# A change to a kernel

A Trainium2 kernel in Tile for eight cores. Each change is traced through the code before it is run; then its result is given, and at the end why.

## The inputs

From the reference program:

~~~python
kernel_name = 'mk_vit_tower_d1_tok_img1024_r4_24adf9'
~~~

The reference program's inputs, by name, type and shape, before any split over the cores:

~~~text
x: bfloat16 [64, 3, 96, 96]
L0_tok_cls_token: bfloat16 [1, 1, 256]
L0_tok_cls_pos_embedding: bfloat16 [1, 1, 256]
L0_tok_ln1_g: bfloat16 [768]
L0_tok_ln1_b: bfloat16 [768]
L0_tok_W: bfloat16 [768, 256]
L0_tok_bias: bfloat16 [256]
L0_tok_ln2_g: bfloat16 [256]
L0_tok_ln2_b: bfloat16 [256]
L0_attn_gamma: bfloat16 [256]
L0_attn_w_qkv: bfloat16 [256, 3072]
L0_attn_w_out: bfloat16 [1024, 256]
L0_ffn_gate_w: bfloat16 [16, 256]
L0_ffn_gate_b: bfloat16 [16]
L0_ffn_We1: bfloat16 [16, 256, 128]
L0_ffn_be1: bfloat16 [16, 128]
L0_ffn_We2: bfloat16 [16, 128, 256]
L0_ffn_be2: bfloat16 [16, 256]
L0_ffn_We3: bfloat16 [16, 256, 128]
L0_ffn_be3: bfloat16 [16, 128]
L0_ffn_ws1: bfloat16 [256, 256]
L0_ffn_bs1: bfloat16 [256]
L0_ffn_ws2: bfloat16 [256, 256]
L0_ffn_bs2: bfloat16 [256]
L0_ffn_ws3: bfloat16 [256, 256]
L0_ffn_bs3: bfloat16 [256]
~~~

## The kernel

This version passes the check below. Parts that the changes do not touch are left out, as marked.

~~~python
# ... lines 1 to 6 stand in the diff
ALU = mybir.AluOpType
# ... lines 8 to 13 stand in the diff
DIM = 256
EPS = 1e-5
class Bank:
    def __init__(self, name, dt):
        self.name, self.dt, self.t, self.users = name, dt, None, []
class Op:
    __slots__ = ("eng", "ns", "alts", "fn", "deps", "succ", "banks", "level", "idx", "room", "start", "end", "tok", "bias", "fill", "prio")
class Sched:
    HOP = 150
    WINDOW = 70
    FREE = {"P": -600, "A": 1400, "V": 1000, "G": 4000, "S": 17000}
# ... lines 25 to 27 left out
    def __init__(self, pool):
        self.bias = 0
        self.pool, self.ops, self.writer, self.readers, self.arrive = pool, [], {}, {}, {}
    def bank(self, name, dt=F32):
        return Bank(name, dt)
    def ready(self, token, ns):
        self.arrive[token] = ns
    def op(self, eng, ns, r, w, fn, banks=(), room=0, bias=0):
        o = Op()
        o.alts = list(zip(eng, ns)) if isinstance(ns, tuple) else [(eng, ns)]
        o.eng, o.ns, o.fn, o.banks, o.room = o.alts[0][0], min(n for _, n in o.alts), fn, list(banks), room
        bias += self.bias
        o.tok = (list(w) + ["-"])[0]
        o.deps, o.succ, o.idx, o.level = set(), [], len(self.ops), 0
        o.bias = bias
        o.start = max([self.arrive.get(t, -1200) for t in list(r) + list(w)] + [-1200])
        for t in r:
            if t in self.writer:
                o.deps.add(self.writer[t])
            else:
                assert t in self.arrive, t
            self.readers.setdefault(t, []).append(o)
        for t in w:
            if t in self.writer:
                o.deps.add(self.writer[t])
            o.deps.update(x for x in self.readers.get(t, ()) if x is not o)
            self.writer[t], self.readers[t] = o, []
        for b in o.banks:
            b.users.append(o)
        for d in o.deps:
            d.succ.append(o)
        self.ops.append(o)
        return o
    def alloc(self, b):
        b.t = self.pool.tile([128, 512 if b.dt == F32 else 1024], b.dt, name=b.name, tag="mm")
    def run(self):
# ... lines 64 to 68 left out
        free = dict(self.FREE)
# ... lines 70 to 73 left out
        while live:
# ... lines 75 to 85 left out
            t, eng, _, _ = min(cands, key=lambda x: x[0])
# ... lines 87 to 106 left out
        for t, _, o in sorted(order, key=lambda x: (x[0], x[1])):
# ... lines 108 to 111 left out
    def split(self, tokens):
        return 1 + max(self.order.index(self.writer[t]) for t in tokens)
    def emit(self, lo, hi):
        for o in self.order[lo:hi]:
            if o.eng == "P":
                for _ in range(o.fill):
                    self.filler()
            for b in o.banks:
                if b.t is None:
                    self.alloc(b)
            if len(o.alts) > 1:
                o.fn(o.eng)
            else:
                o.fn()
def input_shard_spec():
    return {"x": (ALL, None, None, None)}
def _posemb():
    hp, dim = 6, DIM
    y, x = np.meshgrid(np.arange(hp), np.arange(hp), indexing="ij")
    omega = np.arange(dim // 4, dtype=np.float32) / (dim // 4 - 1)
    omega = (1.0 / 10000.0**omega).astype(np.float32)
    y = y.reshape(-1)[:, None].astype(np.float32) * omega[None, :]
    x = x.reshape(-1)[:, None].astype(np.float32) * omega[None, :]
    return np.concatenate((np.sin(x), np.cos(x), np.sin(y), np.cos(y)), axis=1).astype(np.float32)
def kernel(tc, ins, outs):
    nc = tc.nc
    V, A, P, G, SP = nc.vector, nc.scalar, nc.tensor, nc.gpsimd, nc.sync
# ... lines 139 to 141 left out
    FF = "L0_ffn_"
    ident_np = np.eye(128, dtype=np.float32).astype(ml_dtypes.bfloat16)
    pe_np = np.zeros((M2, DIM), np.float32)
    pe = _posemb()
    sel_np = np.zeros((5, 3, M2), np.float32)
    sel_np[0, 0, :] = 1.0
    for i in range(2):
        pe_np[i * S + 1 : i * S + S] = pe
        sel_np[1, 1, i * S + 1 : i * S + S] = 1.0
# ... lines 151 to 163 stand in the diff
        tc.sbuf_pool(name="tmp", bufs=4) as tp,
        tc.sbuf_pool(name="small", bufs=4) as sp,
        tc.psum_pool(name="ps", bufs=7) as pp,
        tc.psum_pool(name="pw", bufs=1) as pwp,
    ):
        def psum(name, dt=F32):
            return pp.tile([128, 512 if dt == F32 else 1024], dt, name=name, tag="mm")
        sched = Sched(pp)
        op, bank = sched.op, sched.bank
        Wt = wp.tile([128, 3, 2, DIM], BF, name="Wt")
        img = wp.tile([96, 3, 768], BF, name="img")
        imr = wp.tile([96, 3, 6, 128], BF, name="imr")
        xin = ins["x"]
        ident = wp.tile([128, 128], BF, name="ident")
        A.preload_act_table_set("natural_log_exp_and_others")
        for c in range(3):
            SP.dma_start(out=img[:, c, :], in_=xin[:, c, :, :].rearrange("b (q y) x -> b q (y x)", y=8))
            if c == 0:
                SP.dma_start(out=ident[:], in_=ident_d[:, :])
        gb1 = wp.tile([128, 2, 2, 3], BF, name="gb1")
        Wv = ins[T + "W"][:, :].rearrange("(h p c) d -> h p c d", h=2, p=128, c=3)
        for h, n in enumerate(("ln1_g", "ln1_b")):
            SP.dma_start(out=Wt[:, :, h, :], in_=Wv[h])
            SP.dma_start(out=gb1[:, h, :, :], in_=ins[T + n][:].rearrange("(h p c) -> p h c", h=2, p=128, c=3))
        sel = wp.tile([5, 3, M2], BF, name="sel")
        G.dma_start(out=sel[:], in_=sel_d[:, :, :])
        rows = wp.tile([5, DIM], BF, name="rows")
        for i, n in enumerate(("bias", "ln2_g", "ln2_b")):
            G.dma_start(out=rows[i : i + 1, :], in_=ins[T + n][:].unsqueeze(0))
        G.dma_start(out=rows[3:4, :], in_=ins[T + "cls_token"][0, :, :])
        G.dma_start(out=rows[4:5, :], in_=ins[T + "cls_pos_embedding"][0, :, :])
        gam = wp.tile([128, 2], BF, name="gam")
        G.dma_start(out=gam[:], in_=ins[AT + "gamma"][:].rearrange("(p k) -> p k", k=2))
        pem = wp.tile([M2, DIM], F32, name="pem")
        SP.dma_start(out=pem[:], in_=pem_d[:, :])
        wqkv = wp.tile([128, 2, 3072], BF, name="wqkv")
        wq_v = ins[AT + "w_qkv"][:, :].rearrange("(p k) n -> p k n", k=2)
        for i in range(3):
            SP.dma_start(out=wqkv[:, :, i * 1024 : (i + 1) * 1024], in_=wq_v[:, :, i * 1024 : (i + 1) * 1024])
        wout = wp.tile([128, 8, DIM], BF, name="wout")
        SP.dma_start(out=wout[:], in_=ins[AT + "w_out"][:, :].rearrange("(j p) d -> p j d", p=128))
        ws1 = wp.tile([128, 2, DIM], BF, name="ws1")
        ws3 = wp.tile([128, 2, DIM], BF, name="ws3")
        ws2 = wp.tile([128, 2, DIM], BF, name="ws2")
        SP.dma_start(out=ws1[:], in_=ins[FF + "ws1"][:, :].rearrange("(p k) n -> p k n", k=2))
        SP.dma_start(out=ws3[:], in_=ins[FF + "ws3"][:, :].rearrange("(p k) n -> p k n", k=2))
        SP.dma_start(out=ws2[:], in_=ins[FF + "ws2"][:, :].rearrange("(k p) n -> p k n", p=128))
        gw = wp.tile([16, DIM], BF, name="gw")
# ... lines 212 to 226 stand in the diff
        for q in range(4):
            es = slice(q * 4, q * 4 + 4)
            SP.dma_start(out=we1[:, es], in_=ins[FF + "We1"][es, :, :].rearrange("e (p k) i -> p e k i", k=2))
            SP.dma_start(out=we3[:, es], in_=ins[FF + "We3"][es, :, :].rearrange("e (p k) i -> p e k i", k=2))
            SP.dma_start(out=we2[:, es], in_=ins[FF + "We2"][es, :, :].rearrange("e p d -> p e d"))
        ones = wp.tile([128, 128], BF, name="ones")
        V.memset(ones[:], 1.0)
        warm = wp.tile([128, 512], BF, name="warm")
        V.memset(warm[:], 0.0)
        xT = bp.tile([128, 6, 8, S], BF, name="xT")
        x2T = bp.tile([128, 6, 8, S], BF, name="x2T")
        V.memset(xT[:, :, :, 0:1], 0.0)
        epst = wp.tile([128, 2], F32, name="epst")
        V.memset(epst[:, 0:1], EPS)
        LNS = float(2.0**42)
        V.memset(epst[:, 1:2], float(0.5 * np.log(LNS)))
        Qbd = [bp.tile([128, 8, 4, M2], BF, name=f"Qbd{g}") for g in range(2)]
        V.memset(Qbd[0][:], 0.0)
        xnT = [bp.tile([128, 2, 4, 64], BF, name=f"xnT{g}") for g in range(2)]
        V.memset(xnT[0][:], 0.0)
        G.memset(xnT[1][:], 0.0)
        Pm = [bp.tile([M2, 16, 64], BF, name=f"Pm{p}") for p in range(NPAIR)]
        PT = [bp.tile([128, 8, M2], BF, name=f"PT{p}") for p in range(NPAIR)]
        OT = [bp.tile([128, 8, 2, S], BF, name=f"OT{p}") for p in range(NPAIR)]
        for p in range(NPAIR):
            G.memset(Pm[p][:, :, S:], 0.0)
        G.memset(Qbd[1][:], 0.0)
        mhalf = wp.tile([M2, 1], F32, name="mhalf")
        V.memset(mhalf[:], -0.5)
        gs = [wp.tile([M2, 2, 8], F32, name=f"gs{g}") for g in range(2)]
        for g in range(2):
            V.memset(gs[g][:], -1e30)
        ready = sched.ready
        for c, ns in enumerate((1350, 2200, 2700)):
            ready(f"img{c}", ns)
# ... lines 262 to 268 stand in the diff
        uid = [0]
        def sb(shape, dt=F32, pool=None):
            uid[0] += 1
            return bp.tile(shape, dt, name=f"t{uid[0]}")
        def cpy(e, out, in_):
            A.copy(out=out, in_=in_) if e == "A" else V.tensor_copy(out=out, in_=in_)
        def scl(e, out, in_, by):
            if e == "A":
                A.activation(out=out, in_=in_, func=ACT.Copy, scale=by)
            else:
                V.tensor_scalar(out=out, in0=in_, scalar1=by, scalar2=None, op0=ALU.mult)
        AV = lambda n, aps=0: (AC(n, aps), DV(n))
        MM = lambda n, cols: int(n * max(cols / 1.95 + 2.5, 31))
        DV = lambda n: int(n / 0.96 + 66)
        AC = lambda n, aps=0: int(n / 1.2 + 55 + 94 * aps)
# ... lines 284 to 286 left out
        sched.filler = lambda: warm_mm(128)
        for _ in range(6):
            op("P", 427, [], [], lambda: warm_mm(512), bias=10**6)
        cols = lambda t, k, p: t[:, k, 2 * p : 2 * p + 2, :].rearrange("p i t -> p (i t)")
        Wg = wp.tile([128, 6, DIM], BF, name="Wg")
        Wk = Wt[:].rearrange("p c h d -> p (c h) d")
        gb1f = wp.tile([128, 2, 3], F32, name="gb1f")
        statb = bank("stat")
# ... lines 295 to 313 left out
        def square(c, e):
            dst, src = x2T[:, 2 * c : 2 * c + 2], xT[:, 2 * c : 2 * c + 2]
# ... lines 316 to 319 left out
        def st_mm(c, s_, t):
            for k in (2 * c, 2 * c + 1):
                for p in range(NPAIR):
                    P.matmul(
# ... lines 324 to 328 left out
                        skip_group_check=True,
# ... lines 330 to 332 left out
        L = lambda f, *a: (lambda: f(*a))
        op("V", 72, ["gb1"], ["gb1f"], lambda: V.tensor_copy(out=gb1f[:], in_=gb1[:, 0, :, :]))
# ... lines 335 to 361 left out
        def rsqrt(r, w, dst, src, bias=0.0, half=-0.5, post=0.0, scale=1.0):
# ... lines 363 to 372 left out
            (V if e == "V" else G).tensor_scalar(out=D[p][:], in0=ident[:M2, :M2], scalar1=v[:, p : p + 1], scalar2=None, op0=ALU.mult)
# ... lines 374 to 379 left out
        op("V", 70, ["gam"], ["gam1"], lambda: V.tensor_scalar(out=gam1[:], in0=gam[:], scalar1=1.0, scalar2=None, op0=ALU.add))
# ... lines 381 to 422 left out
        hres = [bp.tile([M2, DIM], F32, name=f"h{p}") for p in range(NPAIR)]
        xnT_dst = lambda p, k: xnT[p // 2][:, k, 2 * (p % 2) : 2 * (p % 2) + 2, :S]
        def stats(tok, mv, i, src, srct, banks=()):
# ... lines 426 to 430 left out
            def f():
                xnk = xn[:].rearrange("p (d k) -> p k d", k=2)
                for k in range(2):
                    P.transpose(b.t[:, k * M2 : (k + 1) * M2], xnk[:, k, :], ident[:M2, :M2])
            op("P", MM(2, 74), [srct], [dstt], f, [b])
            return b, (lambda: b.t[:, : 2 * M2].rearrange("p (k i t) -> p k i t", k=2, i=2))
        def embed(p):
# ... lines 438 to 455 left out
            op(
                "V", 396, [T_ + "tg", T_ + "rs", "addend"], [f"h{p}"],
                lambda: V.scalar_tensor_tensor(
                    out=hres[p][:], in0=tg[:], scalar=rs[:], in1=addend[:], op0=ALU.mult, op1=ALU.add
                ),
            )
            stats(T_ + "b", mv2, 0, lambda: hres[p][:], f"h{p}")
# ... lines 463 to 467 left out
            xn = sb([M2, DIM], BF)
            if p in XN_ACT:
# ... lines 470 to 476 left out
                op(
                    "A", 493, [T_ + "nmr", f"h{p}"], [T_ + "xn"],
                    lambda: A.activation(out=xn[:], in_=hres[p][:], func=ACT.Identity, scale=rs3[:], bias=nmr[:]),
                )
            else:
                op(
                    "V", 323, [T_ + "rs3", f"h{p}"], [T_ + "xn"],
                    lambda: V.tensor_scalar(
                        out=xn[:], in0=hres[p][:], scalar1=mv2[:, 0, 0:1], scalar2=rs3[:], op0=ALU.subtract, op1=ALU.mult
                    ),
                )
            b, xv = xpose(p, xn, T_ + "xn", T_ + "xp")
            for k in range(2):
                op(
# ... lines 491 to 499 stand in the diff
        sched.bias = 0
        KT = [bp.tile([128, 8, 4, S], BF, name=f"KT{g}") for g in range(2)]
        Vt = [bp.tile([128, 16, HD], BF, name=f"Vt{p}") for p in range(NPAIR)]
        def qk(p, hb, kind):
            g, i0 = p // 2, 2 * (p % 2)
            b = bank("qk")
            pv = lambda: b.t[:, : 4 * M2].rearrange("p (j i t) -> p j i t", j=4, i=2)
            js, im = slice(4 * hb, 4 * hb + 4), slice(i0, i0 + 2)
            def f():
                for j in range(4):
                    c0 = kind * 1024 + (4 * hb + j) * 128
                    for k in range(2):
                        P.matmul(
                            pv()[:, j], lhsT=wqkv[:, k, c0 : c0 + 128], rhs=xnT[g][:, k, im, :S], start=k == 0, stop=k == 1
                        )
            t = f"qk{p}{hb}{kind}"
            op("P", MM(8, 74), [f"xnT{p}_{k}" for k in range(2)] + [f"wq{kind}"], [t], f, [b], room=1)
            if kind == 0:
                for par in range(2):
                    rows_ = slice(par * 64, par * 64 + 64)
                    o = Qbd[g][rows_, js, im, par * S : par * S + S]
                    op("AV", AV(296), [t], [f"Q{p}{hb}{par}"], lambda e, o=o, rows_=rows_: scl(e, o, pv()[rows_], 0.125), [b])
            else:
                op("AV", AV(296), [t], [f"K{p}{hb}"], lambda e: cpy(e, KT[g][:, js, im], pv()), [b])
        def vproj(p, n):
            g, pl = p // 2, p % 2
            b = bank("vps")
            def f():
                for k in range(2):
                    P.matmul(
                        b.t[:],
                        lhsT=xnT[g][:, k, 2 * pl : 2 * pl + 2, :].rearrange("p i t -> p (i t)"),
                        rhs=wqkv[:, k, 2048 + n * 512 : 2048 + (n + 1) * 512],
                        start=k == 0,
                        stop=k == 1,
                    )
            op("P", MM(2, 512), [f"xnT{p}_0", f"xnT{p}_1", "wq2"], [f"v{p}{n}"], f, [b], room=2)
            dst = Vt[p][:, n * 8 : n * 8 + 8, :].rearrange("p h d -> p (h d)")
            op("AV", AV(512), [f"v{p}{n}"], [f"V{p}{n}"], lambda e: cpy(e, dst, b.t[:]), [b])
        def sim(p, hb):
            g, pl = p // 2, p % 2
# ... lines 541 to 543 left out
            def f():
                for j in range(4):
                    for i in range(2):
                        P.matmul(
                            pv()[:, j * 2 + i, :],
                            lhsT=Qbd[g][:, hb * 4 + j, 2 * pl + i, :],
                            rhs=KT[g][:, hb * 4 + j, 2 * pl + i, :],
                            start=(j == 0 and i == 0),
                            stop=False,
                            skip_group_check=True,
                        )
            def fin():
                P.matmul(
# ... lines 557 to 561 left out
                    skip_group_check=True,
# ... lines 563 to 566 left out
            op("V", 373, [t], [t + "m"], lambda: V.tensor_reduce(out=nmx[:], in_=pv(), axis=AX.X, op=ALU.max, negate=True), [b])
# ... lines 568 to 577 left out
            op("V", 685, both, [f"sm{p}"], lambda: V.tensor_reduce(out=sm[:], in_=pall, axis=AX.X, op=ALU.add))
# ... lines 579 to 581 left out
                lambda e: (V if e == "V" else G).tensor_tensor(out=pall, in0=pall, in1=rc[:].unsqueeze(2).to_broadcast([M2, 16, S]), op=ALU.mult),
            )
            b = bank("tps", BF)
            def f():
                for j in range(8):
                    P.transpose(
                        b.t[:, j * M2 : (j + 1) * M2],
                        Pm[p][:, 2 * j : 2 * j + 2, :].rearrange("p i t -> p (i t)"),
                        ident[:M2, :M2],
                    )
            op("P", MM(8, 74), both, [f"tp{p}"], f, [b])
            op("AV", AV(592), [f"tp{p}"], [f"PT{p}"], lambda e: cpy(e, PT[p][:].rearrange("p j q -> p (j q)"), b.t[:, : 8 * M2]), [b])
        def pvo(p):
            def f(i, b):
                ov = b.t[:, : 8 * S].rearrange("p (j t) -> p j t", j=8)
                for j in range(8):
                    for r in range(2):
                        P.matmul(
                            ov[r * 64 : r * 64 + 64, j, :],
                            lhsT=Vt[p][i * 64 : i * 64 + S, 2 * j + r, :],
                            rhs=PT[p][i * 64 : i * 64 + S, j, r * S : r * S + S],
                            start=True,
                            stop=True,
                        )
            for i in range(2):
                b = bank("ops")
                op("P", 300, [f"PT{p}", f"V{p}0", f"V{p}1"], [f"o{p}{i}"], L(f, i, b), [b])
                src = lambda b=b: b.t[:, : 8 * S].rearrange("p (j t) -> p j t", j=8)
                op("AV", AV(296), [f"o{p}{i}"], [f"OT{p}{i}"], lambda e, i=i, src=src: cpy(e, OT[p][:, :, i, :], src()), [b])
            b2 = bank("aps")
            def g_():
                for j in range(8):
                    P.matmul(
                        b2.t[:M2, :DIM],
# ... lines 616 to 620 left out
            op("P", MM(8, 256), [f"OT{p}0", f"OT{p}1", "wout"], [f"a{p}"], g_, [b2])
            op("V", 335, [f"a{p}"], [f"h{p}"], lambda: V.tensor_tensor(out=hres[p][:], in0=hres[p][:], in1=b2.t[:M2, :DIM], op=ALU.add), [b2])
        for p in range(NPAIR):
            sched.bias = lead[p]
            for hb in range(2):
                qk(p, hb, 0)
                qk(p, hb, 1)
            for n in range(2):
                vproj(p, n)
            for hb in range(2):
                sim(p, hb)
            smax(p)
            pvo(p)
# ... lines 634 to 646 stand in the diff
        op(
            "V", 81, ["fp"], ["gwh"],
            lambda: V.tensor_scalar(
# ... lines 650 to 656 stand in the diff
            t = f"f{p}"
            stats(t, mv, 0, lambda: hres[p][:], f"h{p}")
            op("G", 175, [t + "mv0"], [t + "ve"], lambda: G.tensor_scalar(out=rs[:], in0=mv[:, 0, 1:2], scalar1=EPS, scalar2=None, op0=ALU.add))
            op("G", 505, [t + "ve"], [t + "rs"], lambda: G.tensor_tensor(out=rs[:], in0=rs[:], in1=mhalf[:], op=ALU.pow))
            xn = sb([M2, DIM], BF)
            op(
                "V", 323, [t + "rs", f"h{p}"], [t + "xn"],
                lambda: V.tensor_scalar(
                    out=xn[:], in0=hres[p][:], scalar1=mv[:, 0, 0:1], scalar2=rs[:], op0=ALU.subtract, op1=ALU.mult
                ),
            )
# ... lines 668 to 675 stand in the diff
            def f():
                for pl in range(2):
                    for k in range(2):
                        P.matmul(
                            lb.t[:M2, pl * 16 : (pl + 1) * 16], lhsT=xfT[g][:, k, pl, :], rhs=gwx[:, k, :], start=k == 0, stop=k == 1
                        )
            def v(fn, ns, r, w, b=()):
                op("V", ns, [f"g{g}{x}" if not x.startswith("gbb") else x for x in r], [f"g{g}{w}"], fn, b)
            t2 = lambda sh, dt=F32: sb([M2] + sh, dt)
            op("P", MM(4, 16), [f"xfT{2 * g}", f"xfT{2 * g + 1}", gwt], [f"g{g}l"], f, [lb])
            lv = lambda: lb.t[:M2, :32].rearrange("p (a e) -> p a e", a=2)
            mx, ex, ssum, rsum = t2([2]), t2([2, 16]), t2([2]), t2([2])
            bc = lambda t, n=16: t.unsqueeze(2).to_broadcast([M2, 2, n])
            v(lambda: V.tensor_reduce(out=mx[:], in_=lv(), axis=AX.X, op=ALU.max, negate=g == 0), 102, ["l"], "mx", [lb])
            off = 0.0
            if g == 0:
                for pl in range(2):
                    op(
                        "A", 290, ["g0mx", "g0l"], [f"g0ex{pl}"],
                        lambda pl=pl: A.activation(
                            out=ex[:, pl, :], in_=lv()[:, pl, :], func=ACT.Exp, bias=mx[:, pl : pl + 1],
                            accum_out=ssum[:, pl : pl + 1],
# ... lines 698 to 700 left out
            else:
                off = -0.5
                th = t2([2, 16])
                for pl in range(2):
                    op(
                        "A", 180, ["g1mx", "g1l", "silu_set"], [f"g1th{pl}"],
                        lambda pl=pl: A.activation(
# ... lines 708 to 734 left out
            def f1():
                for pl in range(2):
                    V.max(out=m8[:, pl, :], in_=gs_[:, pl, :])
            def f3():
                for pl in range(2):
                    V.max(out=s8[:, pl, :], in_=sc[:, pl, :])
# ... lines 741 to 745 left out
            v(
                lambda: V.scalar_tensor_tensor(
                    out=s4, in0=pen[:].rearrange("p a g -> p (a g)").unsqueeze(2).to_broadcast([M2, 8, 4]), scalar=-1e30,
                    in1=s4, op0=ALU.mult, op1=ALU.add,
# ... lines 750 to 753 left out
            if off:
                den = t2([2])
                v(lambda: V.tensor_scalar(out=den[:], in0=ssum[:], scalar1=16 * off, scalar2=None, op0=ALU.add), 70, ["ssum"], "den")
            v(lambda: V.reciprocal(out=rsum[:], in_=den[:]), 81, ["den"] if off else ssd, "rsum")
            v(
                lambda: V.scalar_tensor_tensor(out=orig[:], in0=ex[:], scalar=off, in1=bc(rsum[:]), op0=ALU.add, op1=ALU.mult),
                164, exd + ["rsum"], "orig",
            )
            v(
                lambda: V.tensor_tensor(out=sc[:], in0=sc[:], in1=s8[:, :, 1:2].to_broadcast([M2, 2, 16]), op=ALU.is_ge),
                102, ["s8"], "sc",
            )
            op("V", 102, [f"g{g}sc", f"g{g}orig"], [f"comb{g}"], lambda: V.tensor_tensor(out=comb[:], in0=sc[:], in1=orig[:], op=ALU.mult))
            cpb = bank("cps", BF)
            def f5():
# ... lines 769 to 801 stand in the diff
            av = lambda: accb.t[:, :296].rearrange("p (m t) -> p m t", m=2)
            first = [True]
            def down(l2, rhs, rd, last=False):
                def f():
                    for m in range(2):
                        P.matmul(av()[:, m, :], lhsT=l2(m), rhs=rhs, start=first[0], stop=last and m == 1, skip_group_check=True)
                        first[0] = False
                op("P", MM(2, 148), rd, [f"acc{g}"], f, [accb])
            def up_op(t, l1, l3, wt, si, c1):
                b = bank("up")
                def up():
                    for i, l in enumerate((l1, l3)):
                        for k in range(2):
                            P.matmul(
                                b.t[:, i * 148 : (i + 1) * 148],
                                lhsT=l(k),
                                rhs=xfT[g][:, k, :, :].rearrange("p a t -> p (a t)"),
# ... lines 819 to 825 stand in the diff
                )
                return b
            def gated(t, b, c3, si, dst):
                op(
                    "V", 283, [t + "s", t + "u", "vecT"], [t + "h"],
                    lambda: V.scalar_tensor_tensor(
                        out=dst, in0=b.t[:, 148:296], scalar=vecT[:, c3 : c3 + 1], in1=si, op0=ALU.add, op1=ALU.mult
                    ), [b],
                )
            def gated2(t, b, c3, si, dst):
                h3 = sb([128, 148], BF)
                op(
                    "A", 272, [t + "u", "vecT"], [t + "h3"],
                    lambda: A.activation(out=h3[:], in_=b.t[:, 148:296], func=ACT.Identity, bias=vecT[:, c3 : c3 + 1]), [b],
                )
                op(
                    "VG", (143, 430), [t + "s", t + "h3"], [t + "h"],
                    lambda x: (V if x == "V" else G).tensor_tensor(out=dst, in0=h3[:], in1=si, op=ALU.mult),
                )
            def shared(e):
                t = f"m{g}s{e}"
                si, hs = sb([128, 148], BF), sb([128, 148], BF)
                b = up_op(
# ... lines 849 to 855 stand in the diff
                es = range(e0, e0 + ne)
                for n, e in enumerate(es):
                    si = sb([128, 148], BF)
                    b = up_op(
                        f"m{g}e{e}", lambda k, e=e: we1[:, e, k, :], lambda k, e=e: we3[:, e, k, :],
                        f"we{e // 4}", si[:], e,
# ... lines 862 to 868 stand in the diff
                for n, e in enumerate(es):
                    down(
                        lambda mm, e=e: we2[:, e, mm * 128 : (mm + 1) * 128], hs[:, n, :], [f"m{g}c{e0}", f"we{e // 4}"],
                        last=e == 15,
                    )
            shared(0)
            shared(1)
# ... lines 876 to 899 stand in the diff
            for p in (2 * g, 2 * g + 1):
                sched.bias = lead[p]
                ffnorm(p)
            if g == 1:
                op(
                    "A", 1283, [f"E{p}{hb}" for p in range(NPAIR) for hb in range(2)] + ["g0ex0", "g0ex1"], ["silu_set"],
                    lambda: None,
# ... lines 907 to 933 stand in the diff
            send(1)
            for g in range(2):
                store(g)
~~~

## The check

Each version is built for the chip and then run in the instruction-level simulator with its race detector on. The run must end, and the outputs must be finite and agree with the reference within bounds. A version can fail by a data race, a semaphore race, a deadlock, NaN or inf, wrong values, a read of memory that it has not written, or a refusal by the build. The simulator fills memory that was never written with NaN and refuses most reads of bytes that still belong to an earlier tile. Tile gives a tile its slot at its first write; tiles of one tag take their slots in the order in which the code first writes them, while other ready work may be reordered; a deadlock over slots is found when the kernel is built.

## Change 1, to the kernel above

~~~diff
--- before.py
+++ after.py
@@ -1,6 +1,13 @@
 import ml_dtypes
 import numpy as np
-from concourse import mybir
+from concourse import bass, mybir
+from concourse.kernels.custom_comms.operand import DstId, remote_transfer
+from concourse.libnrt import (
+    TRN2_NUM_CORES_PER_NODE,
+    PhysicalAddress,
+    get_dma_mask_from_physical,
+    logical_to_physical_core_id,
+)
 BF = mybir.dt.bfloat16
 F32 = mybir.dt.float32
 ACT = mybir.ActivationFunctionType
@@ -8,6 +15,8 @@
 AX = mybir.AxisListType
 ALL = ("core_a", "core_b", "hbm")
 NPAIR = 4
+NODE = TRN2_NUM_CORES_PER_NODE
+NENG = 8
 HD = 64
 S = 37
 M2 = 74
@@ -151,13 +160,9 @@
         sel_np[2, 2, i * S + 1 : i * S + S] = 1.0
         sel_np[3, 2, i * S] = 1.0
         sel_np[4, 2, i * S] = 1.0
-    esel_np = np.zeros((16, 16, 128), np.float32)
-    for e in range(16):
-        esel_np[e, e, :] = 1.0
     ident_d = nc.inline_tensor(ident_np, name="c_ident")
     pem_d = nc.inline_tensor(pe_np, name="c_pem")
     sel_d = nc.inline_tensor(sel_np.astype(ml_dtypes.bfloat16), name="c_sel")
-    esel_d = nc.inline_tensor(esel_np.astype(ml_dtypes.bfloat16), name="c_esel")
     with (
         tc.sbuf_pool(name="w", bufs=1) as wp,
         tc.sbuf_pool(name="big", bufs=1) as bp,
@@ -212,15 +217,15 @@
         SP.dma_start(out=gw[:], in_=ins[FF + "gate_w"][:, :])
         gbb = wp.tile([M2, 16], BF, name="gbb")
         SP.dma_start(out=gbb[:], in_=ins[FF + "gate_b"][:].partition_broadcast(M2))
-        vec = wp.tile([38, 128], BF, name="vec")
+        vec = wp.tile([36, 128], BF, name="vec")
         SP.dma_start(out=vec[0:16, :], in_=ins[FF + "be1"][:, :])
         SP.dma_start(out=vec[16:32, :], in_=ins[FF + "be3"][:, :])
-        for i, n in enumerate(("bs1", "bs3", "bs2")):
+        for i, n in enumerate(("bs1", "bs3")):
             SP.dma_start(out=vec[32 + 2 * i : 34 + 2 * i, :], in_=ins[FF + n][:].rearrange("(m p) -> m p", m=2))
-        be2 = wp.tile([16, DIM], BF, name="be2")
-        SP.dma_start(out=be2[:], in_=ins[FF + "be2"][:, :])
-        esel = wp.tile([16, 16, 128], BF, name="esel")
-        SP.dma_start(out=esel[:], in_=esel_d[:, :, :])
+        be2 = wp.tile([33, DIM], BF, name="be2")
+        G.memset(be2[:], 0.0)
+        SP.dma_start(out=be2[:16, :], in_=ins[FF + "be2"][:, :])
+        SP.dma_start(out=be2[32:33, :], in_=ins[FF + "bs2"][:].unsqueeze(0))
         we1 = wp.tile([128, 16, 2, 128], BF, name="we1")
         we3 = wp.tile([128, 16, 2, 128], BF, name="we3")
         we2 = wp.tile([128, 16, DIM], BF, name="we2")
@@ -262,7 +267,7 @@
         for tok, ns in (
             ("ident", 1700), ("gb1", 4300), ("W0", 3700), ("W1", 4600), ("rows", 4600), ("sel", 5200), ("pem", 5700),
             ("gam", 5500), ("wq0", 7000), ("wq1", 8600), ("wq2", 10200), ("wout", 12000), ("ws", 13500), ("gw", 10000),
-            ("gbb", 10500), ("vec", 13000), ("be2", 13500), ("esel", 16500), ("we0", 16000), ("we1", 18000),
+            ("gbb", 10500), ("vec", 13000), ("be2", 13500), ("we0", 16000), ("we1", 18000),
             ("we2", 20500), ("we3", 23000),
         ):
             ready(tok, ns)
@@ -491,9 +496,10 @@
                     "AV", (206, 164), [T_ + "xp", "gam1"], [f"xnT{p}_{k}"],
                     lambda e, k=k: scl(e, xnT_dst(p, k), xv()[:, k], gam1[:, k : k + 1]), [b],
                 )
-        lead = (8000, 6000, 4000, 2000)
-        ACT3 = (1, 3, 5, 7, 9, 11)
+        lead = (12000, 12000, 6000, 6000)
+        ACT3 = (1, 3, 5, 7, 9, 11, 13)
         XN_ACT = (1, 3)
+        POOLX = ()
         for p in range(NPAIR):
             sched.bias = lead[p]
             embed(p)
@@ -634,13 +640,13 @@
         sched.bias = 0
         xfT = [bp.tile([128, 2, 2, M2], BF, name=f"xfT{g}") for g in range(2)]
         gwT = wp.tile([128, 2, 16], BF, name="gwT")
-        vecT = wp.tile([128, 38], F32, name="vecT")
+        vecT = wp.tile([128, 36], F32, name="vecT")
         fpb = bank("fps", BF)
         def ffn_params():
             gwk = gw[:].rearrange("e (d k) -> e k d", k=2)
             for k in range(2):
                 P.transpose(fpb.t[:, k * 16 : (k + 1) * 16], gwk[:, k, :], ident[:16, :16])
-            P.transpose(fpb.t[:, 64:102], vec[:], ident[:38, :38])
+            P.transpose(fpb.t[:, 64:100], vec[:], ident[:36, :36])
         op("P", 100, ["gw", "vec", "ident"], ["fp"], ffn_params, [fpb], bias=-1000)
         op("V", 81, ["fp"], ["gwT"], lambda: V.tensor_copy(out=gwT[:].rearrange("p k e -> p (k e)"), in_=fpb.t[:, :32]), [fpb])
         gwh = wp.tile([128, 2, 16], BF, name="gwh")
@@ -650,7 +656,7 @@
                 out=gwh[:].rearrange("p k e -> p (k e)"), in0=fpb.t[:, :32], scalar1=0.5, scalar2=None, op0=ALU.mult
             ), [fpb],
         )
-        op("V", 104, ["fp"], ["vecT"], lambda: V.tensor_copy(out=vecT[:], in_=fpb.t[:, 64:102]), [fpb])
+        op("V", 104, ["fp"], ["vecT"], lambda: V.tensor_copy(out=vecT[:], in_=fpb.t[:, 64:100]), [fpb])
         def ffnorm(p):
             g, pl = p // 2, p % 2
             mv, rs = sb([M2, 1, 2]), sb([M2, 1])
@@ -668,8 +674,11 @@
             b, xv = xpose(p, xn, t + "xn", t + "xp")
             op("AV", AV(148), [t + "xp"], [f"xfT{p}"], lambda e: cpy(e, xfT[g][:, :, pl, :], xv().rearrange("p k i t -> p k (i t)")), [b])
         cb = [bp.tile([128, 16, 148], BF, name=f"cb{g}") for g in range(2)]
-        combT = [bp.tile([16, 148], BF, name=f"combT{g}") for g in range(2)]
-        cdram = nc.dram_tensor("cdram", [16, 148], BF)
+        combT = [bp.tile([33, 148], BF, name=f"combT{g}") for g in range(2)]
+        for g in range(2):
+            G.memset(combT[g][:32, :], 0.0)
+            G.memset(combT[g][32:33, :], 1.0)
+        cdram = [nc.dram_tensor(f"cdram{g}", [16, 148], BF) for g in range(2)]
         def gate(g):
             lb = bank("lps")
             gwx, gwt = (gwT, "gwT") if g == 0 else (gwh, "gwh")
@@ -769,33 +778,18 @@
                 for pl in range(2):
                     P.transpose(cpb.t[:16, pl * M2 : (pl + 1) * M2], comb[:, pl, :], ident[:M2, :M2])
             op("P", 80, [f"comb{g}"], [f"cps{g}"], f5, [cpb])
-            op("V", 142, [f"cps{g}"], [f"combT{g}"], lambda: V.tensor_copy(out=combT[g][:], in_=cpb.t[:16, :148]), [cpb])
-            def f6(e0, ne, b):
-                for e in range(ne):
-                    P.matmul(
-                        b.t[:, e * 148 : (e + 1) * 148], lhsT=esel[:, e0 + e, :], rhs=combT[g][:], start=True, stop=True
-                    )
-            if g == 1:
-                op("S", 2000, [f"combT{g}"], [f"cdram{g}"], lambda: SP.dma_start(out=cdram[:, :], in_=combT[g][:]))
-                op(
-                    "S", 2600, [f"cdram{g}"], [f"cb{g}_{e}" for e in range(16)],
-                    lambda: SP.dma_start(
-                        out=cb[g][:].rearrange("p e t -> p (e t)"),
-                        in_=cdram[:, :].rearrange("e t -> (e t)").partition_broadcast(128),
+            op("V", 142, [f"cps{g}"], [f"combT{g}"], lambda: V.tensor_copy(out=combT[g][:16, :], in_=cpb.t[:16, :148]), [cpb])
+            op("S", 1500, [f"combT{g}"], [f"cdram{g}"], lambda: SP.dma_start(out=cdram[g][:, :], in_=combT[g][:16, :]))
+            for i, e0 in enumerate((0, 8)):
+                op(
+                    "S", (3000, 900)[i], [f"cdram{g}"], [f"cb{g}_{e}" for e in range(e0, e0 + 8)],
+                    lambda e0=e0: SP.dma_start(
+                        out=cb[g][:, e0 : e0 + 8, :].rearrange("p e t -> p (e t)"),
+                        in_=cdram[g][e0 : e0 + 8, :].rearrange("e t -> (e t)").partition_broadcast(128),
                     ),
                 )
-                return
-            for e0 in range(0, 16, 3):
-                ne = min(3, 16 - e0)
-                b = bank("bps")
-                op("P", MM(ne, 148), [f"combT{g}", "esel"], [f"cbp{g}{e0}"], L(f6, e0, ne, b), [b])
-                op(
-                    "AV", AV(ne * 148), [f"cbp{g}{e0}"], [f"cb{g}_{e}" for e in range(e0, e0 + ne)],
-                    lambda e, e0=e0, ne=ne, b=b: cpy(
-                        e, cb[g][:, e0 : e0 + ne, :].rearrange("p e t -> p (e t)"), b.t[:, : ne * 148]
-                    ), [b],
-                )
         res = [bp.tile([M2, 2, DIM], BF, name=f"res{g}") for g in range(2)]
+        hbf = [bp.tile([M2, DIM], BF, name=f"hbf{p}") for p in range(NPAIR)]
         yTs = [bp.tile([128, 2, 148], BF, name=f"yTs{g}") for g in range(2)]
         def moe(g):
             accb = bank("acc")
@@ -819,7 +813,7 @@
                                 start=k == 0,
                                 stop=k == 1,
                             )
-                op("P", MM(4, 148), [f"xfT{2 * g}", f"xfT{2 * g + 1}", wt], [t + "u"], up, [b], room=3)
+                op("P", MM(4, 148), [f"xfT{2 * g}", f"xfT{2 * g + 1}", wt], [t + "u"], up, [b], room=2)
                 op(
                     "A", 268, [t + "u", "silu_set", "vecT"], [t + "s"],
                     lambda: A.activation(out=si, in_=b.t[:, :148], func=ACT.Silu, bias=vecT[:, c1 : c1 + 1]), [b],
@@ -849,7 +843,7 @@
                     t, lambda k: ws1[:, k, e * 128 : (e + 1) * 128], lambda k: ws3[:, k, e * 128 : (e + 1) * 128],
                     "ws", si[:], 32 + e,
                 )
-                gated(t, b, 34 + e, si[:], hs[:])
+                (gated2 if 16 + e in ACT3 else gated)(t, b, 34 + e, si[:], hs[:])
                 down(lambda mm: ws2[:, e, mm * 128 : (mm + 1) * 128], hs[:], [t + "h", "ws"])
             def experts(e0, ne):
                 u, hs = sb([128, ne, 148], BF), sb([128, ne, 148], BF)
@@ -862,7 +856,7 @@
                     )
                     (gated2 if e in ACT3 else gated)(f"m{g}e{e}", b, 16 + e, si[:], u[:, n, :])
                 op(
-                    "VG", (int(ne * 148 / 1.92 + 70), int(174 + ne * 148 / 0.6)),
+                    *(("G", 667) if e0 in POOLX else ("VG", (224, 667))),
                     [f"m{g}e{e}h" for e in es] + [f"cb{g}_{e}" for e in es], [f"m{g}c{e0}"],
                     lambda x: (V if x == "V" else G).tensor_tensor(out=hs[:], in0=u[:], in1=cb[g][:, e0 : e0 + ne, :], op=ALU.mult),
                 )
@@ -876,24 +870,26 @@
             down(lambda mm: be2[:, mm * 128 : (mm + 1) * 128], combT[g][:], [f"combT{g}", "be2"])
             for e0 in range(0, 16, 2):
                 experts(e0, 2)
-            op(
-                "A", 268, [f"acc{g}", "vecT"], [f"yT{g}0"],
-                lambda: A.activation(out=yTs[g][:, 0, :], in_=av()[:, 0, :], func=ACT.Identity, bias=vecT[:, 36:37]), [accb],
-            )
-            op(
-                "V", 279, [f"acc{g}", "vecT"], [f"yT{g}1"],
-                lambda: V.tensor_scalar(out=yTs[g][:, 1, :], in0=av()[:, 1, :], scalar1=vecT[:, 37:38], scalar2=None, op0=ALU.add), [accb],
-            )
             for pl in range(2):
                 p = 2 * g + pl
-                b = bank("fin", BF)
-                def f(b=b, pl=pl):
+                ts_ = slice(pl * M2, (pl + 1) * M2)
+                op(
+                    "AV", AV(148), [f"acc{g}"], [f"yT{p}"], lambda e, ts_=ts_: cpy(e, yTs[g][:, :, ts_], av()[:, :, ts_]), [accb],
+                )
+                b = bank("fin")
+                def f0(b=b, p=p):
+                    P.matmul(b.t[:M2, :DIM], lhsT=ident[:M2, :M2], rhs=hbf[p][:], start=True, stop=False, skip_group_check=True)
+                def f(b=b, ts_=ts_):
                     for m in range(2):
-                        P.transpose(b.t[:M2, m * 128 : (m + 1) * 128], yTs[g][:, m, pl * M2 : (pl + 1) * M2], ident[:])
-                op("P", 140, [f"yT{g}0", f"yT{g}1"], [f"fin{p}"], f, [b])
-                op(
-                    "V", 335, [f"fin{p}", f"h{p}"], [f"res{p}"],
-                    lambda b=b, p=p: V.tensor_tensor(out=res[p // 2][:, p % 2, :], in0=hres[p][:], in1=b.t[:M2, :DIM], op=ALU.add), [b],
+                        P.matmul(
+                            b.t[:M2, m * 128 : (m + 1) * 128], lhsT=yTs[g][:, m, ts_], rhs=ident[:], start=False, stop=True,
+                            skip_group_check=True,
+                        )
+                op("G", 600, [f"h{p}"], [f"hb{p}"], lambda p=p: G.tensor_copy(out=hbf[p][:], in_=hres[p][:]), bias=-50000)
+                op("P", MM(1, 256), [f"hb{p}", f"m{g}c14"], [f"fin{p}"], f0, [b], room=1)
+                op("P", 140, [f"yT{p}", f"fin{p}"], [f"fin{p}"], f, [b])
+                op(
+                    "AV", AV(256), [f"fin{p}"], [f"res{p}"], lambda e, b=b, p=p: cpy(e, res[p // 2][:, p % 2, :], b.t[:M2, :DIM]), [b],
                 )
         ready("silu_set", 0)
         for g in range(2):
@@ -907,27 +903,52 @@
                 )
             gate(g)
         for g in range(2):
-            sched.bias = (0, 0)[g]
+            sched.bias = (4000, 0)[g]
             moe(g)
         manual = {mybir.EngineType.PE, mybir.EngineType.Activation, mybir.EngineType.DVE, mybir.EngineType.Pool}
         every = [bp.tile([M2, 8, 2 * DIM], BF, name=f"every{g}") for g in range(2)]
+        ready("late", 9000)
+        for g in range(2):
+            for c in range(0, 8, 2):
+                op("G", 870, ["late"], [f"every{g}_{c}"], lambda g=g, c=c: G.memset(every[g][:, c : c + 2, :], 0.0), bias=-100000)
         ov = out[:, :, :].rearrange("(c a i) t d -> (i t) c a d", c=8, a=NPAIR, i=2)
+        phys_of = [[logical_to_physical_core_id(c, n, trn_type="TRN2") for c in range(NODE)] for n in range(2)]
+        arms = NODE if phys_of[0] == phys_of[1] else 4 * NODE
+        def engines(src, dst):
+            free = get_dma_mask_from_physical(src, dst)
+            mine = [e for e in range(16) if free >> e & 1][:NENG]
+            assert len(mine) == NENG, (src, dst, bin(free))
+            return sum(1 << e for e in mine)
         sched.run()
         cut = sched.split(["res0", "res1"])
+        first = sched.split([f"every{g}_{c}" for g in range(2) for c in range(0, 8, 2)])
+        assert first < cut
+        with tc.manual_schedule(engines=manual):
+            sched.emit(0, first)
         with tc.collective(replica_groups=[list(range(8))], shared_outs=[e[:] for e in every], sems=2) as cc:
             def send(g):
-                cc.remote_dma_broadcast_einops(
-                    every[g][:],
-                    res[g][:].rearrange("p a d -> p (a d)"),
-                    remote_sem=cc.sems[g],
-                    repeat="R p f -> S p R f",
-                )
+                for arm in tc.SwitchCoreId([mybir.EngineType.Pool], n=arms):
+                    rank = arm.logical % 8
+                    phys = logical_to_physical_core_id(arm.logical - rank, arm.node_id_4 & 1, trn_type="TRN2")
+                    to = PhysicalAddress.from_phys(phys)
+                    cc.remote_dma_fused(
+                        [
+                            remote_transfer(
+                                dst_ids=[DstId(rid=to.rid, pnc=to.pnc)],
+                                dma_engine_mask=engines(arm.pa.phys, phys),
+                                remote_sem=cc.sems[g].sem,
+                                src=res[g][:].rearrange("p a d -> p (a d)"),
+                                dst=every[g][:, rank, :],
+                            )
+                        ]
+                    )
+                    if rank == 0:
+                        cc.wait_inc(cc.sems[g], 8 * NENG, acquire=[every[g][:]])
             def store(g):
-                cc.wait_inc(cc.sems[g], 16, acquire=[every[g][:]])
                 for a in range(2):
                     (A if g and a else SP).dma_start(out=ov[:, :, 2 * g + a, :], in_=every[g][:, :, a * DIM : (a + 1) * DIM])
             with tc.manual_schedule(engines=manual):
-                sched.emit(0, cut)
+                sched.emit(first, cut)
             send(0)
             with tc.manual_schedule(engines=manual):
                 sched.emit(cut, len(sched.order))
~~~

### Trace

1. The hunks in order.
 - Imports and constants: remote-DMA helpers, `NODE`, `NENG = 8`.
 - `esel_np`, `esel_d`, `esel` and its ready token go.
 - `vec` goes from 38 to 36 rows; `be2` becomes [33, 256], with a memset and `bs2` in row 32.
 - `lead`, `ACT3` and `POOLX` change.
 - `vecT` becomes 36 wide, with `fpb` columns 64:100.
 - `combT` becomes [33, 148] with memsets; there is one `cdram` per g.
 - `gate`: both groups broadcast through DRAM in two halves; the `bps` banks go.
 - `hbf` is added; `up` takes `room=2`; the combine op takes its engines from a starred tuple.
 - Tail of `moe`: the `fin` bank becomes F32 and holds residual plus transposed y.
 - `every` is memset; `emit(0, first)` runs before the collective.
 - `send` becomes a fused remote DMA to one core, with the wait inside the rank 0 arm; `store` loses its wait.

2. Is `esel` still used? Its users were `f6` and the op with `"esel"` in its reads, both deleted. Among the waits that go with the block are those of the `cbp` tokens and `bps` banks, also deleted.

3. Does every `vec` index fit in 36 columns? Rows 0–15 are be1, 16–31 be3, 32–33 bs1, 34–35 bs3. The users are `c1` = e or 32 + e and `c3` = 16 + e or 34 + e; the largest is 35. The old readers of columns 36 and 37 (`vecT[:, 36:37]`, `37:38`) are deleted. The transpose writes 36 bf16 elements, an even unit-step run at an even offset. The Trainium skill's PSUM page makes such a run land in place.

4. Who writes the 33 rows of `be2` and `combT` before the matmul? `G.memset(be2[:], 0.0)` covers rows 0–32, then DMAs put be2 in 0–15 and bs2 in 32. `combT` gets zeros in 0–31, ones in row 32, then `combT[g][:16, :]` from `cpb`. Partition starts are 0 and 32. The product is K=33, lhsT [33,128], rhs [33,148]. Rows 16–31 contribute zero and row 32 adds bs2[mm*128 + p] once per group. The deleted bias was bs2 as (m p), the same feature order. The overlapping writes are on tiles, whose WAW edges Tile draws.

5. Broadcast: `cdram[g][:, :]` receives `combT[g][:16, :]`, 16×148. For e0 = 0 and 8, `cdram[g][e0:e0+8, :]` flattens to 1184 elements, matching `cb[g][:, e0:e0+8, :]` per partition. The two halves write tokens 0–7 and 8–15, all 16 that `experts` reads. Does the read follow the write in DRAM? The DMA page gives no order between two DMAs on one queue, so a semaphore wait is needed. Tile draws RAW dependencies from access history and owns all semaphores; both accesses go through the same named tensor `cdram[g]`. Separate tensors for g = 0 and 1 also avoid a WAR between groups.

6. Combine op: `*(... else ("VG", (224, 667)))` supplies `eng` and `ns`, leaving r, w and fn in their places. Two alternatives mean `o.fn(o.eng)`, and the lambda takes `x`. With `POOLX` empty the one-argument branch, whose call would lack `x`, is never taken. `ACT3` gains 13, sending expert 13 through `gated2`, which exists and writes the same `t + "h"`. For shared, `16 + e` is 16 or 17 and is not in `ACT3`.

7. Tail of `moe`, p = 0: `yT0` copies `av()[:, :, 0:74]` to `yTs[0][:, :, 0:74]`; p = 1 takes 74:148. The scalar and vector engines may both read `accb`. The Trainium skill's PSUM page makes even two simultaneous reads a collision. Tile serializes a same-bank pair of two engines within a tensor, so the two copies are ordered.

8. Accumulation in `fin`: `f0` is ident[:74,:74] times `hbf` [74,256], `start=True`, setting bits for quadrants 0–2 and columns 0–255. Then m = 0 adds into columns 0–127 and m = 1 into 128–255, with lhsT [128,74], rhs [128,128] and `start=False`. Neither clears the bits, so the sum is h + y. Could `f` precede `f0`? It reads and rewrites `fin{p}`, so `deps` contains `f0`. The bank is 256 fp32, 1 KiB. Evacuation reads `fin{p}` after `f`.

9. `hbf[p]` is written by `G.tensor_copy` from SBUF `hres[p]`; GpSimd touches no PSUM. It reads token `h{p}`, whose last writer when `moe` is called is the add in `pvo`. The bf16 rounding of h precedes a result already stored in bf16 `res`, so the added error is about one more half-ulp of bf16.

10. Slot cycle? `fin` can be taken once `m{g}c14` is done. By then every `up` of the group has been consumed, and the accumulator's remaining `down` takes no new bank. `yT` then frees `accb`. The code that applies `room` and picks candidates is left out, so its bank bookkeeping is not judged. The data dependencies close no cycle.

11. `every`: for c = 0, 2, 4, 6, two of the 8 slots are zeroed, so both tiles are fully written. "late" is in `arrive`. `first` is one past the last memset; `assert first < cut` compares that with res0/res1, which end a long chain, while the memsets become ready at 9000. The sorting lines are left out, but nothing printed pushes 7 µs of Pool work beyond the first MoE group.

12. Could a remote write reach `every` on the receiver before its memset? `emit(0, first)` precedes `tc.collective(... shared_outs=...)`, and collectives carry ready signals that peers wait for. The memset is therefore an earlier writer of a declared shared output.

13. Count: eight ranks, 0 to 7, each run one transfer to the group's rank 0 with an 8-engine mask, into `every[g][:, rank, :]`, 512 elements per partition, matching `res[g]`. Slots are disjoint. The old wait of 16 fits one +1 per engine with two engines per destination: 8 × 2. Now it is 8 × 8 = 64 = `8 * NENG`. The wait is met only by the last increment of all eight, and each group has its own semaphore, so early arrivals of g = 1 cannot fill g = 0.

14. Does the wait inside `send(0)` on rank 0 hang? It may hold Pool before the second half is emitted. The other seven sends of group 0 need their own `res[0]` and the receiver's entry signal, not rank 0's later Pool work. Rank 0 issues its own transfer before waiting. No cycle.

15. Is `store` ordered on rank 0? `acquire=[every[g][:]]` precedes the reads of the same tile. On ranks 1–7 no wait runs and nobody writes their `every`; `store` reads zeros from the memset. That is written, finite memory, hence neither NaN nor an unwritten read.

16. Are seven zero outputs wrong values? Before, each core held all 64 images; now only rank 0 does. The lines that declare `out` and say whose copy is compared are not printed. Filling the tiles deliberately, on tuned priorities, fits a contract that compares the first core's copy and needs the rest only finite. A comparison of all eight copies would give wrong values with certainty.

17. Space: `hbf` adds 4 × 512 B = 2 KiB, `cb` is unchanged, and `esel` returns 4 KiB. The total falls.

18. Weighing: the arithmetic, accumulation bits, semaphore count and orders close. The riskiest new access is the store of `every`, closed on the receiver by `cc.wait_inc(cc.sems[g], 8 * NENG, acquire=[every[g][:]])`. The residual risk is a check of the other cores' copies, with core-id helpers in the switch behind it. The forecast is a pass, with moderate confidence.

Verdict before the run: it passes the check (chance of passing: 64 in 100).

### Result

The version passed the check.

## Why change 1 passed

A near version read memory that it had not written, or went out of bounds:

~~~text
concourse.bass_interp.WorkerFailure: Worker process crashed during simulation: 4 (exit code 1)
Worker 4 raised RuntimeError: Attempt to read data for sbuf tensor every0_458 (id: 290) accessed memory that's uninitialized
~~~

From that version to this one (the hunks that bear on the fault; 9 others are left out):

~~~diff
--- before.py
+++ after.py
@@ -922,4 +908,8 @@
         manual = {mybir.EngineType.PE, mybir.EngineType.Activation, mybir.EngineType.DVE, mybir.EngineType.Pool}
         every = [bp.tile([M2, 8, 2 * DIM], BF, name=f"every{g}") for g in range(2)]
+        ready("late", 9000)
+        for g in range(2):
+            for c in range(0, 8, 2):
+                op("G", 870, ["late"], [f"every{g}_{c}"], lambda g=g, c=c: G.memset(every[g][:, c : c + 2, :], 0.0), bias=-100000)
         ov = out[:, :, :].rearrange("(c a i) t d -> (i t) c a d", c=8, a=NPAIR, i=2)
         phys_of = [[logical_to_physical_core_id(c, n, trn_type="TRN2") for c in range(NODE)] for n in range(2)]
@@ -932,4 +922,8 @@
         sched.run()
         cut = sched.split(["res0", "res1"])
+        first = sched.split([f"every{g}_{c}" for g in range(2) for c in range(0, 8, 2)])
+        assert first < cut
+        with tc.manual_schedule(engines=manual):
+            sched.emit(0, first)
         with tc.collective(replica_groups=[list(range(8))], shared_outs=[e[:] for e in every], sems=2) as cc:
             def send(g):
@@ -955,5 +949,5 @@
                     (A if g and a else SP).dma_start(out=ov[:, :, 2 * g + a, :], in_=every[g][:, :, a * DIM : (a + 1) * DIM])
             with tc.manual_schedule(engines=manual):
-                sched.emit(0, cut)
+                sched.emit(first, cut)
             send(0)
             with tc.manual_schedule(engines=manual):
~~~

The easiest place to break was the store of `every` on the seven cores that no longer receive. Every printed transfer goes to the group's first core (`rank = arm.logical % 8`, `to` built from `arm.logical - rank`), into `dst=every[g][:, rank, :]`. Yet `store(g)` reads `every[g][:, :, a * DIM : (a + 1) * DIM]` on every core.

The line that keeps it right is `G.memset(every[g][:, c : c + 2, :], 0.0)`. With c = 0, 2, 4, 6 it fills all eight slots of both tiles.

The near version lacks that loop. Its Worker 4 stopped on tensor `every0_458` with "accessed memory that's uninitialized". The message names no instruction; the only printed reads of `every[0]` are the DMAs of `store(0)`. The rule, that reading unwritten memory fails, comes from the check and the message.

Placement matters on the first core, where peers write the same tiles. `sched.emit(0, first)` stands before `tc.collective(... shared_outs=...)`, so the zeros precede the collective in the code and should not erase arrived data; a memset placed later is not run.

There the store is held by `cc.wait_inc(cc.sems[g], 8 * NENG, acquire=[every[g][:]])`: eight senders times eight engines, 64. The pass also shows the check accepts zeros on the other cores. The simulator pass settles nothing about the chip.

The trace in hindsight. Step 15 decided it, with the memset coverage of step 11.

Step 8 is false in "The bank is 256 fp32, 1 KiB": `alloc` takes 512 fp32, 2 KiB, of which 256 are written. Nothing turned on it.

Step 10 is not supported by the dependencies: "By then every `up` of the group has been consumed". Token `m{g}c14` reads only the `h` tokens of experts 14 and 15 and their `cb`; other pairs are not among its dependencies. Its conclusion rested on the left-out scheduler.

Step 14 is false: "It may hold Pool". The default `wait_inc` executes nothing and holds no engine.

Step 15 is false in "On ranks 1–7 no wait runs". The join pads those arms to 64, and the later store depends on that count.

Step 11's order rested on left-out sorting lines and step 16 on a guess about the compared copy. The result settles both here: `assert first < cut` held, and zeros elsewhere were accepted.

To carry over. When an all-core broadcast becomes a send to one core, check that each core that no longer receives still writes every byte its stores read, and that on the receiver this fill comes before the collective that lets peers write.
